# A change to a kernel

A Trainium2 kernel in Tile for eight cores. Each change is traced through the code before it is run; then its result is given, and at the end why.

## The inputs

From the reference program:

~~~python
kernel_name = 'mk_decoder_postln_d1_seqx_r4_33bc7c'
~~~

The reference program's inputs, by name, type and shape, before any split over the cores:

~~~text
x: bfloat16 [16, 256, 256]
ctx_2048: bfloat16 [16, 77, 512]
L0_attn_Wqkv: bfloat16 [256, 768]
L0_attn_Wproj: bfloat16 [256, 256]
L0_attn_bproj: bfloat16 [256]
L0_xattn_w_qkv: bfloat16 [768, 256]
L0_xattn_w_proj: bfloat16 [256, 256]
L0_xattn_b_proj: bfloat16 [256]
L0_ffn_router_w: bfloat16 [8, 256]
L0_ffn_router_b: bfloat16 [8]
L0_ffn_gate_w: bfloat16 [8, 1024, 256]
L0_ffn_up_w: bfloat16 [8, 1024, 256]
L0_ffn_down_w: bfloat16 [8, 256, 1024]
~~~

## The kernel

This version passes the check below.

~~~python
import contextlib
import concourse.bass as bass
import concourse.tile as tile
from concourse import mybir
from concourse.libnrt import PhysicalAddress, get_dma_mask_from_physical, logical_to_physical_core_id
FP32 = mybir.dt.float32
BF16 = mybir.dt.bfloat16
U32 = mybir.dt.uint32
AF = mybir.ActivationFunctionType
ALU = mybir.AluOpType
AX = mybir.AxisListType
B = 2
N = 256
C = 256
H = 16
D = 16
NC = 77
T = 4
E = 8
F = 1024
CAP = 96
MAIN = 64
REM = 32
EPS = 1e-5
NEG = -1e30
GROUPS = [list(range(8))]
def input_shard_spec():
    all8 = ("core_a", "core_b", "hbm")
    return {
        "x": (all8, None, None),
        "ctx_2048": (all8, None, None),
        "L0_ffn_gate_w": (all8, None, None),
        "L0_ffn_up_w": (all8, None, None),
        "L0_ffn_down_w": (all8, None, None),
    }
def first_bits(mask, n):
    out = 0
    for _ in range(n):
        low = mask & -mask
        assert low, "too few engines"
        out |= low
        mask ^= low
    return out
def bc(ap, pos, n):
    v = ap.unsqueeze(pos)
    shape = list(v.shape)
    shape[pos] = n
    return v.to_broadcast(shape)
def kernel(tc, ins, outs):
    nc = tc.nc
    ins = {k: v[tuple(slice(None) for _ in v.shape)] for k, v in ins.items()}
    x, ctx = ins["x"], ins["ctx_2048"]
    out = outs[0][:, :, :]
    wqkv, wproj, bproj = ins["L0_attn_Wqkv"], ins["L0_attn_Wproj"], ins["L0_attn_bproj"]
    wqkv2, wproj2, bproj2 = ins["L0_xattn_w_qkv"], ins["L0_xattn_w_proj"], ins["L0_xattn_b_proj"]
    rw, rb = ins["L0_ffn_router_w"], ins["L0_ffn_router_b"]
    gw, uw, dw = ins["L0_ffn_gate_w"], ins["L0_ffn_up_w"], ins["L0_ffn_down_w"]
    with contextlib.ExitStack() as ctxs, tc.sbuf_pool(name="sb", bufs=1) as sb, tc.psum_pool(name="ps", bufs=1) as ps, \
         tc.manual_schedule(engines={mybir.EngineType.PE, mybir.EngineType.Activation}):
        def tl(name, shape, dt=BF16, tag=None, bufs=1):
            return sb.tile(shape, dt, name=name, tag=tag or name, bufs=bufs)
        def bank(tag, shape, dt=FP32):
            return ps.tile(shape, dt, name=tag, tag=tag, bufs={"sc": 2, "av": 2, "m": 2}[tag])
        queue = []
        now = [0]
        def later(n, fn):
            queue.append((now[0] + n, len(queue), fn))
        def tick():
            now[0] += 1
            while True:
                due = [q for q in queue if q[0] <= now[0]]
                if not due:
                    return
                q = min(due, key=lambda q: q[:2])
                queue.remove(q)
                q[2]()
        def flush():
            while queue:
                tick()
        x_sb = [tl(f"x_sb{b}", [128, 2, C]) for b in range(B)]
        w_qkv = tl("w_qkv", [128, 2, 768])
        nc.sync.dma_start(x_sb[0][:], x[0].rearrange("(u p) c -> p u c", p=128))
        nc.scalar.dma_start(w_qkv[:], wqkv.rearrange("(k p) c -> p k c", p=128))
        nc.sync.dma_start(x_sb[1][:], x[1].rearrange("(u p) c -> p u c", p=128))
        raw = tl("raw", [128, 6144])
        gw_n = raw[:, 0:2048].rearrange("p (k c) -> p k c", c=C)
        uw_n = raw[:, 2048:4096].rearrange("p (k c) -> p k c", c=C)
        dw_n = raw[:, 4096:6144].rearrange("p (k c) -> p k c", c=F)
        nc.sync.dma_start(gw_n, gw.rearrange("e (k p) c -> p (e k) c", p=128))
        nc.scalar.dma_start(uw_n, uw.rearrange("e (k p) c -> p (e k) c", p=128))
        nc.sync.dma_start(dw_n, dw.rearrange("e (k p) c -> p (e k) c", p=128))
        w_proj = tl("w_proj", [128, 2, C])
        nc.scalar.dma_start(w_proj[:], wproj.rearrange("(k p) c -> p k c", p=128))
        bp_bc = tl("bp_bc", [128, C])
        nc.sync.dma_start(bp_bc[:], bproj.partition_broadcast(128))
        w2_n = tl("w2_n", [128, 6, C])
        nc.sync.dma_start(w2_n[:], wqkv2.rearrange("(k p) c -> p k c", p=128))
        ctx_sb = tl("ctx_sb", [NC, B, 512])
        nc.sync.dma_start(ctx_sb[:], ctx.rearrange("b m c -> m b c"))
        wp2_n = tl("wp2_n", [128, 2, C])
        nc.sync.dma_start(wp2_n[:], wproj2.rearrange("(k p) c -> p k c", p=128))
        bp2_bc = tl("bp2_bc", [128, C])
        nc.sync.dma_start(bp2_bc[:], bproj2.partition_broadcast(128))
        rw_n = tl("rw_n", [E, C])
        nc.sync.dma_start(rw_n[:], rw)
        rb_n = tl("rb_n", [1, E])
        nc.sync.dma_start(rb_n[:], rb.unsqueeze(0))
        ones = tl("ones", [128, 128])
        nc.vector.memset(ones[:], 1.0)
        warm = bank("av", [128, 512])
        for _ in range(20):
            nc.tensor.matmul(warm[:, 0:128], ones[:], ones[:], start=True, stop=True)
        ident = tl("ident", [128, 128])
        nc.gpsimd.affine_select(out=ident[:], in_=ones[:], pattern=[[-1, 128]], compare_op=ALU.is_equal,
                                fill=0.0, base=0, channel_multiplier=1)
        hmask = tl("hmask", [128, 8, 64])
        nc.gpsimd.memset(hmask[:], 1.0)
        nc.gpsimd.affine_select(out=hmask[:], in_=hmask[:], pattern=[[-16, 8], [0, 64]], compare_op=ALU.is_ge,
                                fill=0.0, base=0, channel_multiplier=1)
        nc.gpsimd.affine_select(out=hmask[:], in_=hmask[:], pattern=[[16, 8], [0, 64]], compare_op=ALU.is_ge,
                                fill=0.0, base=15, channel_multiplier=-1)
        identf = tl("identf", [128, 128], FP32)
        nc.gpsimd.tensor_copy(identf[:], ident[:])
        onesf = tl("onesf", [1, 128], FP32)
        nc.gpsimd.memset(onesf[:], 1.0)
        rb_f = tl("rb_f", [1, E], FP32)
        nc.gpsimd.tensor_copy(rb_f[:], rb_n[:])
        neghalf = tl("neghalf", [128, 1], FP32)
        nc.gpsimd.memset(neghalf[:], -0.5)
        KS = [0, 56, 120, 176]
        band = tl("band", [80, 4, 64])
        nc.gpsimd.memset(band[:], 0.0)
        for j in range(4):
            off = KS[j] - 64 * j
            nc.gpsimd.affine_select(out=band[:, j, :], in_=band[:, j, :], pattern=[[1, 64]], compare_op=ALU.is_ge,
                                    fill=NEG, base=8 - off, channel_multiplier=-1)
            nc.gpsimd.affine_select(out=band[:, j, :], in_=band[:, j, :], pattern=[[-1, 64]], compare_op=ALU.is_ge,
                                    fill=NEG, base=8 + off, channel_multiplier=1)
        v1 = [tl(f"v1{b}", [80, 4, H, 17]) for b in range(B)]
        v2 = [tl(f"v2{b}", [128, 2, H, 17]) for b in range(B)]
        ve = tl("ve", [NC, B, H, 17])
        for t_ in (v1[0], v1[1], v2[0], v2[1], ve):
            nc.gpsimd.memset(t_[:].rearrange("p a h e -> p (a h) e")[:, :, 16:17], 1.0)
        upper = tl("upper", [128, 128])
        nc.gpsimd.affine_select(out=upper[:], in_=ones[:], pattern=[[1, 128]], compare_op=ALU.is_gt,
                                fill=0.0, base=0, channel_multiplier=-1)
        iota_e = tl("iota_e", [128, E], FP32)
        nc.gpsimd.iota(iota_e[:], pattern=[[1, E]], base=0, channel_multiplier=0, allow_small_or_imprecise_dtypes=True)
        iota_s = tl("iota_s", [128, CAP])
        nc.gpsimd.iota(iota_s[:], pattern=[[1, CAP]], base=1, channel_multiplier=0, allow_small_or_imprecise_dtypes=True)
        x1b = [tl(f"x1b{b}", [128, 2, C], FP32) for b in range(B)]
        x1h = [tl(f"x1h{b}", [128, 2, C]) for b in range(B)]
        x2h = [tl(f"x2h{b}", [128, 2, C]) for b in range(B)]
        x2l = [tl(f"x2l{b}", [128, 2, C]) for b in range(B)]
        w_gu = tl("w_gu", [128, E, 4096])
        w_dn = tl("w_dn", [128, E, 2048])
        w_mine = tl("w_mine", [128, 6144])
        w2T = tl("w2T", [128, 2, 768])
        wp2T = tl("wp2T", [128, 2, C])
        rwT = tl("rwT", [128, 2, E], FP32)
        keT = tl("keT", [128, 2, B, NC])
        def ln_stats(src):
            st = tl("st", [128, 6], FP32, bufs=4)
            nc.vector.bn_stats(st[:], src)
            mv = tl("mv", [128, 2], FP32, bufs=4)
            nc.vector.bn_aggr(mv[:], st[:])
            rs = tl("rs", [128, 1], FP32, bufs=4)
            nc.vector.tensor_scalar_add(rs[:], mv[:, 1:2], EPS)
            nc.gpsimd.tensor_tensor(rs[:], rs[:], neghalf[:], op=ALU.pow)
            return mv[:, 0:1], rs[:]
        def normalise(eng, dst, src, mr):
            eng.tensor_scalar(dst, src, mr[0], mr[1], op0=ALU.subtract, op1=ALU.mult)
        def broadcast(dst, src):
            with tc.collective(replica_groups=GROUPS, shared_outs=[dst], sems=1) as cc:
                (recv,) = cc.sems
                inc = cc.remote_dma_broadcast_einops(dst, src, remote_sem=recv, repeat="R p f -> S p R f")
                cc.wait_inc(recv, inc, acquire=[dst])
        def to_rank0(cc, sem, dst, src):
            for arm in tc.SwitchCoreId([mybir.EngineType.Pool]):
                rank = arm.logical % 8
                root = logical_to_physical_core_id(arm.logical - rank, arm.node_id_4)
                pa = PhysicalAddress.from_phys(root, node_id=arm.node_id_4)
                mask = first_bits(get_dma_mask_from_physical(int(arm) % 128, root), 8)
                cc.remote_dma(dst[:, rank], src, remote_sem=sem, pid=pa.pnc, routing_id=pa.rid, dma_engine_mask=mask)
                if rank == 0:
                    cc.wait_inc(sem, 64, acquire=[dst])
        def weights():
            for wi, wn in enumerate((gw_n, uw_n)):
                for k in range(2):
                    pt = bank("m", [128, 1024], BF16)
                    for f in range(8):
                        nc.tensor.transpose(pt[:, f * 128:(f + 1) * 128], wn[:, f, k * 128:(k + 1) * 128], ident[:])
                    dst = w_mine[:, wi * 2048 + k * 1024: wi * 2048 + (k + 1) * 1024]
                    (nc.scalar.copy if k else nc.vector.tensor_copy)(dst, pt[:])
                    yield
            broadcast(w_gu[:], w_mine[:, 0:4096])
            for g in range(2):
                pt = bank("m", [128, 1024], BF16)
                for f4 in range(4):
                    f = g * 4 + f4
                    for k in range(2):
                        nc.tensor.transpose(pt[:, f4 * 256 + k * 128: f4 * 256 + (k + 1) * 128],
                                            dw_n[:, k, f * 128:(f + 1) * 128], ident[:])
                dst = w_mine[:, 4096 + g * 1024: 4096 + (g + 1) * 1024]
                (nc.scalar.copy if g else nc.vector.tensor_copy)(dst, pt[:])
                yield
            broadcast(w_dn[:], w_mine[:, 4096:6144])
            yield
        def setup2():
            for b in range(B):
                nc.gpsimd.tensor_copy(ve[:, b, :, 0:16], ctx_sb[:, b, 256:512].rearrange("m (h d) -> m h d", d=16))
            for k in range(2):
                pt = bank("m", [128, 1024], BF16)
                for m in range(6):
                    nc.tensor.transpose(pt[:, m * 128:(m + 1) * 128], w2_n[:, m, k * 128:(k + 1) * 128], ident[:])
                nc.vector.tensor_copy(w2T[:, k, :], pt[:, 0:768])
                yield
            pt = bank("m", [128, 1024], BF16)
            for k in range(2):
                for m in range(2):
                    nc.tensor.transpose(pt[:, k * 256 + m * 128:k * 256 + (m + 1) * 128], wp2_n[:, m, k * 128:(k + 1) * 128], ident[:])
                nc.tensor.transpose(pt[:, 512 + k * 8:512 + k * 8 + 8], rw_n[:, k * 128:(k + 1) * 128], ident[0:E, 0:E])
            nc.vector.tensor_copy(wp2T[:].rearrange("p k c -> p (k c)"), pt[:, 0:512])
            nc.vector.tensor_copy(rwT[:].rearrange("p k c -> p (k c)"), pt[:, 512:528])
            yield
            pt = bank("m", [128, 1024], BF16)
            for a in range(2):
                for b in range(B):
                    o = (a * 2 + b) * 128
                    nc.tensor.transpose(pt[:, o:o + NC], ctx_sb[:, b, a * 128:(a + 1) * 128], ident[0:NC, 0:NC])
            ptv = pt[:, 0:512].rearrange("p (a b m) -> p a b m", a=2, b=2)[:, :, :, 0:NC]
            nc.vector.tensor_copy(keT[:], ptv)
            yield
        def to_T(src):
            xT = tl("xT", [128, 2, 256], bufs=2)
            pt = bank("m", [128, 2, 2, 128], BF16)
            for k in range(2):
                for u in range(2):
                    nc.tensor.transpose(pt[:, k, u, :], src[:, u, k * 128:(k + 1) * 128], ident[:])
            nc.vector.tensor_copy(xT[:], pt[:].rearrange("p k u t -> p k (u t)"))
            return xT
        def project_q(xT, w, b):
            q = tl("q", [128, 2, 256])
            pq = bank("m", [128, 2, 256])
            for a in range(2):
                for k in range(2):
                    nc.tensor.matmul(pq[:, a, :], w[:, k, a * 128:(a + 1) * 128], xT[:, k, :], start=k == 0, stop=k == 1)
            nc.scalar.copy(q[:], pq[:])
            qm_t = tl("qm", [128, 6144], tag="raw") if b else tl("qm", [128, 4096])
            qm = qm_t[:, 0:4096].rearrange("p (a h q) -> p a h q", a=2, h=8)
            for a in range(2):
                nc.vector.tensor_mul(qm[:, a].rearrange("p h (r q) -> p h r q", r=4),
                                     bc(q[:, a, :].rearrange("p (r q) -> p r q", r=4), 1, 8), bc(hmask[:], 2, 4))
            return qm
        def project_k(xT, w):
            kT = tl("kT", [128, 2, 256], bufs=2)
            pq = bank("m", [128, 2, 256])
            for a in range(2):
                for k in range(2):
                    nc.tensor.matmul(pq[:, a, :], w[:, k, 256 + a * 128:256 + (a + 1) * 128], xT[:, k, :], start=k == 0, stop=k == 1)
            nc.scalar.copy(kT[:], pq[:])
            return kT
        def attn_tail(av, w, resid, done):
            avv = av[:, 0:H * 17].rearrange("p (h e) -> p h e", e=17)
            rc = tl("rc", [128, H], FP32, bufs=4)
            nc.vector.reciprocal(rc[:], avv[:, :, 16])
            ao = tl("ao", [128, H, 16], bufs=2)
            nc.vector.tensor_mul(ao[:], avv[:, :, 0:16], bc(rc[:], 2, 16))
            def step2():
                pt = bank("m", [128, 2, 128], BF16)
                for k in range(2):
                    nc.tensor.transpose(pt[:, k, :], ao[:].rearrange("p h d -> p (h d)")[:, k * 128:(k + 1) * 128], ident[:])
                aoT = tl("aoT", [128, 2, 128], bufs=2)
                (nc.vector.tensor_copy if w is wp2T else nc.scalar.copy)(aoT[:], pt[:])
                def step3():
                    pp = bank("m", [128, C])
                    for k in range(2):
                        nc.tensor.matmul(pp[:], aoT[:, k, :], w[:, k, :], start=k == 0, stop=k == 1)
                    y = tl("y", [128, C], FP32, bufs=2)
                    nc.vector.tensor_add(y[:], pp[:], resid)
                    done(y, ln_stats(y[:]))
                later(1, step3)
            later(1, step2)
        def p1_proj(b, st):
            for u in range(2):
                nc.gpsimd.tensor_add(x1b[b][:, u, :], x_sb[b][:, u, :], bp_bc[:])
            xT = to_T(x_sb[b])
            yield
            st["q"] = project_q(xT, w_qkv, b)
            yield
            st["k"] = project_k(xT, w_qkv)
            yield
            for jp in range(2):
                pv = bank("m", [128, 2, 256])
                for j2 in range(2):
                    c0 = KS[jp * 2 + j2]
                    for k in range(2):
                        nc.tensor.matmul(pv[0:80, j2, :], xT[:, k, c0:c0 + 80], w_qkv[:, k, 512:768], start=k == 0, stop=k == 1)
                (nc.vector.tensor_copy if jp else nc.scalar.copy)(
                    v1[b][:, 2 * jp:2 * jp + 2, :, 0:16], pv[0:80].rearrange("p j (h d) -> p j h d", d=16))
                yield
        def p1_attn(b, st):
            qT, kT = st["q"], st["k"]
            for jp in range(2):
                cell = {}
                for blk in range(2):
                    sc = bank("sc", [128, 2, 8, 64])
                    for j2 in range(2):
                        j = jp * 2 + j2
                        nc.tensor.matmul(sc[0:80, j2], kT[:, blk, KS[j]:KS[j] + 80], qT[:, blk, :, 64 * j:64 * j + 64],
                                         start=True, stop=False)
                        nc.tensor.matmul(sc[0:80, j2], ident[0:80, 0:80], bc(band[:, j, :], 1, 8), start=False, stop=True)
                    pT = tl("pT", [128, 1024], bufs=3)
                    pv = pT[0:80].rearrange("p (j h q) -> p j h q", j=2, h=8)
                    nc.scalar.activation(pv, sc[0:80], AF.Exp, scale=0.25)
                    def do_av(blk=blk, pv=pv, jp=jp, cell=cell):
                        if blk == 0:
                            cell["av"] = bank("av", [128, 512])
                        av = cell["av"]
                        for h8 in range(8):
                            h = blk * 8 + h8
                            for j2 in range(2):
                                nc.tensor.matmul(av[64 * j2:64 * j2 + 64, h * 17:(h + 1) * 17], pv[:, j2, h8, :],
                                                 v1[b][:, jp * 2 + j2, h, :], start=True, stop=True, tile_position=(0, 64 * j2))
                        if blk == 1:
                            def done(y, mr, u=jp):
                                normalise(nc.vector, x1h[b][:, u, :], y[:], mr)
                                normalise(nc.vector, x1b[b][:, u, :], y[:], mr)
                                nc.gpsimd.tensor_add(x1b[b][:, u, :], x1b[b][:, u, :], bp2_bc[:])
                            attn_tail(av, w_proj, x1b[b][:, jp, :], done)
                    later(2, do_av)
                    tick()
                    yield
        def p2_proj(b, st):
            x1T = to_T(x1h[b])
            yield
            st["q"] = project_q(x1T, w2T, b)
            yield
            st["k"] = project_k(x1T, w2T)
            yield
            pv = bank("m", [128, 2, 256])
            for u in range(2):
                for k in range(2):
                    nc.tensor.matmul(pv[:, u, :], x1T[:, k, u * 128:(u + 1) * 128], w2T[:, k, 512:768], start=k == 0, stop=k == 1)
            nc.vector.tensor_copy(v2[b][:, :, :, 0:16], pv[:].rearrange("p u (h d) -> p u h d", d=16))
            yield
        def p2_attn(b, st):
            qT, kT = st["q"], st["k"]
            cell = {}
            first = [True, True]
            for kb in range(3):
                kp = NC if kb == 0 else 128
                for blk in range(2):
                    for hh in range(2):
                        sc = bank("sc", [128, 4, 256])
                        lhs = keT[:, blk, b, :] if kb == 0 else kT[:, blk, (kb - 1) * 128:kb * 128]
                        for h2 in range(2):
                            h0 = hh * 4 + h2 * 2
                            nc.tensor.matmul(sc[0:kp, 2 * h2:2 * h2 + 2, :], lhs, qT[:, blk, h0:h0 + 2, :], start=True, stop=True)
                        pT = tl("pT", [128, 1024], bufs=3)
                        nc.scalar.activation(pT[0:kp], sc[0:kp].rearrange("p h q -> p (h q)"), AF.Exp, scale=0.25)
                        def do_av(kb=kb, kp=kp, blk=blk, hh=hh, pT=pT):
                            if not cell:
                                cell["av"] = [bank("av", [128, 512]) for _ in range(2)]
                            for h4 in range(4):
                                h = blk * 8 + hh * 4 + h4
                                vv = ve[:, b, h, :] if kb == 0 else v2[b][:, kb - 1, h, :]
                                for u in range(2):
                                    o = h4 * 256 + u * 128
                                    nc.tensor.matmul(cell["av"][u][:, h * 17:(h + 1) * 17], pT[0:kp, o:o + 128], vv,
                                                     start=first[u], stop=kb == 2, skip_group_check=True)
                                    first[u] = False
                            if kb == 2 and blk == 1 and hh == 1:
                                for u in range(2):
                                    def done(y, mr, u=u):
                                        x2f = tl("x2f", [128, C], FP32, bufs=2)
                                        st["x2f", u] = x2f
                                        normalise(nc.vector, x2f[:], y[:], mr)
                                        nc.gpsimd.tensor_copy(x2h[b][:, u, :], x2f[:])
                                        nc.gpsimd.tensor_sub(x2l[b][:, u, :], x2f[:], x2h[b][:, u, :])
                                    attn_tail(cell["av"][u], wp2T, x1b[b][:, u, :], done)
                        later(2, do_av)
                        tick()
                        yield
        def route(b, st):
            pt = bank("m", [128, 2, 2, 128])
            for u in range(2):
                for k in range(2):
                    nc.tensor.transpose(pt[:, u, k, :], s2[b]["x2f", u][:, k * 128:(k + 1) * 128], identf[:])
            x2T = tl("x2T", [128, 2, 2, 128], FP32)
            (nc.scalar.copy if b else nc.vector.tensor_copy)(x2T[:], pt[:])
            yield
            lgp = bank("m", [128, 2, E])
            for u in range(2):
                nc.tensor.matmul(lgp[:, u, :], onesf[0:1, :], rb_f[:], start=True, stop=False)
                for k in range(2):
                    nc.tensor.matmul(lgp[:, u, :], x2T[:, u, k, :], rwT[:, k, :], start=False, stop=k == 1)
            m8 = tl("m8", [128, 2, 8], FP32)
            i8 = tl("i8", [128, 2, 8], U32)
            for u in range(2):
                nc.vector.max(m8[:, u, :], lgp[:, u, :])
                nc.vector.max_index(i8[:, u, :], m8[:, u, :], lgp[:, u, :])
            oh = tl("oh", [128, 2, 2, E], FP32)
            nc.vector.tensor_tensor(oh[:], bc(bc(iota_e[:], 1, 2), 1, 2), bc(i8[:, :, 0:2], 3, E), op=ALU.is_equal)
            oh1, oh2 = oh[:, :, 0, :], oh[:, :, 1, :]
            A = tl("A", [128, 2, E])
            nc.vector.tensor_add(A[:], oh1, oh2)
            yield
            pos = bank("m", [128, 2, E])
            nc.tensor.matmul(pos[:], upper[:], A[:], start=True, stop=False, skip_group_check=True)
            nc.tensor.matmul(pos[:, 1, :], ones[:], A[:, 0, :], start=False, stop=True, skip_group_check=True)
            posm = tl("posm", [128, 2, E])
            nc.vector.scalar_tensor_tensor(posm[:], pos[:], 1.0, A[:], op0=ALU.add, op1=ALU.mult)
            P_t = tl("P_t", [128, 2, 768], tag="w_qkv")
            Pm = P_t[:, :, 0:512].rearrange("p u (e s) -> p u e s", e=E)
            Pr = P_t[:, :, 512:768].rearrange("p u (e s) -> p u e s", e=E)
            for u in range(2):
                nc.vector.tensor_tensor(Pm[:, u], bc(iota_s[:, 0:MAIN], 1, E), bc(posm[:, u, :], 2, MAIN), op=ALU.is_equal)
                nc.vector.tensor_tensor(Pr[:, u], bc(iota_s[:, MAIN:CAP], 1, E), bc(posm[:, u, :], 2, REM), op=ALU.is_equal)
            d = tl("d", [128, 2], FP32)
            nc.gpsimd.tensor_sub(d[:], m8[:, :, 0], m8[:, :, 1])
            th = tl("th", [128, 2], FP32)
            nc.scalar.activation(th[:], d[:], AF.Tanh, scale=0.5)
            gate = tl("gate", [128, 2, E], FP32)
            nc.gpsimd.tensor_sub(gate[:], oh1, oh2)
            nc.gpsimd.tensor_mul(gate[:], gate[:], bc(th[:], 2, E))
            nc.gpsimd.tensor_add(gate[:], gate[:], A[:])
            gateb = tl("gateb", [128, 2, E])
            nc.gpsimd.tensor_scalar_mul(gateb[:], gate[:], 0.5)
            G_t = tl("G_t", [128, 6, C], tag="w2_n")
            G_v = G_t[:].rearrange("p a c -> p (a c)").rearrange("p (u f) -> p u f", u=2)
            Gm = G_v[:, :, 0:512].rearrange("p u (e s) -> p u e s", e=E)
            Gr = G_v[:, :, 512:768].rearrange("p u (e s) -> p u e s", e=E)
            for u in range(2):
                nc.gpsimd.tensor_mul(Gm[:, u], Pm[:, u], bc(gateb[:, u, :], 2, MAIN))
                nc.gpsimd.tensor_mul(Gr[:, u], Pr[:, u], bc(gateb[:, u, :], 2, REM))
            st["G"] = Gm, Gr
            yield
            xg = tl("xg", [128, 2, E, CAP], bufs=2)
            st["xg"] = xg
            for P, n, s0 in ((Pm, MAIN, 0), (Pr, REM, MAIN)):
                for k in range(2):
                    px = bank("m", [128, E, n])
                    for u in range(2):
                        nc.tensor.matmul(px[:], x2h[b][:, u, k * 128:(k + 1) * 128], P[:, u].rearrange("p e s -> p (e s)"),
                                         start=u == 0, stop=u == 1)
                    (nc.vector.tensor_copy if k else nc.scalar.copy)(xg[:, k, :, s0:s0 + n], px[:])
                    yield
        def weights_T(b, st):
            Gm, Gr = st["G"]
            WT_t = tl("WT", [128, 2, 768], tag="WT" if b else "w2T")
            WT = WT_t[:].rearrange("p a c -> p (a c)").rearrange("p (a c) -> p a c", c=256)
            st["WT"] = WT
            for c in range(6):
                pt = bank("m", [128, 256], BF16)
                for u in range(2):
                    src = Gm[:, u, 2 * c:2 * c + 2, :] if c < 4 else Gr[:, u, 4 * (c - 4):4 * (c - 4) + 4, :]
                    nc.tensor.transpose(pt[:, u * 128:(u + 1) * 128], src.rearrange("p e s -> p (e s)"), ident[:])
                (nc.scalar.copy if b else nc.vector.tensor_copy)(WT[:, c, :], pt[:])
                yield
        def ffn(b, st):
            xg = st["xg"]
            cell = {}
            hts = {}
            def scatter(c, ysb, last):
                if not cell:
                    acc = cell["acc"] = bank("av", [128, 2, C])
                    for s, src in enumerate((x2h[b], x2l[b])):
                        nc.tensor.matmul(acc[:].rearrange("p u c -> p (u c)"), ident[:], src[:].rearrange("p u c -> p (u c)"),
                                         start=s == 0, stop=False, skip_group_check=True)
                for u in range(2):
                    nc.tensor.matmul(cell["acc"][:, u, :], st["WT"][:, c, u * 128:(u + 1) * 128], ysb[:],
                                     start=False, stop=last, skip_group_check=True)
            def down(c):
                es = [2 * c, 2 * c + 1] if c < 4 else range(4 * (c - 4), 4 * (c - 4) + 4)
                s0, n = (0, MAIN) if c < 4 else (MAIN, REM)
                yp = bank("m", [128, C])
                for f in range(8):
                    for q, e in enumerate(es):
                        nc.tensor.matmul(yp[n * q:n * q + n, :], hts[e][:, f, s0:s0 + n],
                                         w_dn[:, e, f * 256:(f + 1) * 256],
                                         start=f == 0, stop=f == 7, tile_position=(0, n * q), skip_group_check=True)
                ysb = tl("ysb", [128, C], bufs=2)
                nc.scalar.copy(ysb[:], yp[:])
                later(1, lambda: scatter(c, ysb, c == 5))
            for e in range(E):
                hT = tl("hT", [128, 8, CAP], bufs=6)
                hts[e] = hT
                for f2 in range(2):
                    gu = bank("sc", [128, 2, 512])
                    guv = gu[:, :, 0:4 * CAP].rearrange("p w (q s) -> p w q s", q=4)
                    for w in range(2):
                        for q in range(4):
                            f = f2 * 4 + q
                            for k in range(2):
                                o = w * 2048 + k * 1024 + f * 128
                                nc.tensor.matmul(guv[:, w, q, :], w_gu[:, e, o:o + 128], xg[:, k, e, :], start=k == 0, stop=k == 1)
                    sg = tl("sg", [128, 4, CAP], bufs=2)
                    nc.scalar.activation(sg[:], guv[:, 0], AF.Silu)
                    nc.vector.tensor_mul(hT[:, 4 * f2:4 * f2 + 4, :], sg[:], guv[:, 1])
                    if f2 == 1 and e % 2:
                        later(2, lambda c=e // 2: down(c))
                    if f2 == 1 and e % 4 == 3:
                        later(3, lambda c=4 + e // 4: down(c))
                    tick()
                    yield
            st["cell"] = cell
        def landing(b, st):
            ev_t = tl(f"every{b}", [128, 6144], tag="raw" if b == 0 else "w_mine")
            st["ev"] = ev = ev_t[:, 0:16 * C].rearrange("p (r f) -> p r f", r=8)
            nc.gpsimd.memset(ev, 0.0)
        def finish(b, st):
            acc = st["cell"]["acc"]
            res = tl("res", [128, 2, C], tag=f"x_sb{b}")
            for u in range(2):
                mr = ln_stats(acc[:, u, :])
                normalise(nc.vector, res[:, u, :], acc[:, u, :], mr)
            ev = st["ev"]
            to_rank0(home, home.sems[b], ev, res[:].rearrange("p t c -> p (t c)"))
            ov = out.rearrange("(r b) (u p) c -> b u p r c", b=2, p=128)
            ev4 = ev.rearrange("p r (t c) -> p r t c", c=C)
            for u in range(2):
                (nc.scalar if b and u else nc.sync).dma_start(ov[b, u], ev4[:, :, u, :])
            yield
        s1, s2, s3 = [{}, {}], [{}, {}], [{}, {}]
        def idle(n):
            for _ in range(n):
                yield
        def take(g, n):
            for _ in range(n):
                next(g)
                yield
        def pairs(g):
            for _ in g:
                next(g, None)
                yield
        def chain(*gs):
            for g in gs:
                yield from g
        def interleave(main, side, per=1):
            for _ in main:
                for _ in range(per):
                    next(side, None)
            for _ in side:
                pass
        def run(g, ticks=False):
            for _ in g:
                if ticks:
                    tick()
        run(p1_proj(0, s1[0]))
        interleave(p1_attn(0, s1[0]), weights(), 2)
        run(chain(p1_proj(1, s1[1]), setup2()), ticks=True)
        a1 = p1_attn(1, s1[1])
        next(a1), next(a1)
        interleave(a1, p2_proj(0, s2[0]), 2)
        interleave(p2_attn(0, s2[0]), chain(idle(8), p2_proj(1, s2[1])))
        r0, r1 = route(0, s3[0]), route(1, s3[1])
        interleave(p2_attn(1, s2[1]), chain(idle(6), take(r0, 3)))
        dummy = tl("dummy", [128, 1], FP32)
        nc.scalar.activation(dummy[:], neghalf[:], AF.Silu)
        run(r0)
        w0, w1 = weights_T(0, s3[0]), weights_T(1, s3[1])
        for b in range(B):
            landing(b, s3[b])
        home = ctxs.enter_context(tc.collective(replica_groups=GROUPS, shared_outs=[s3[0]["ev"], s3[1]["ev"]], sems=2))
        interleave(ffn(0, s3[0]), chain(idle(3), pairs(w0), idle(2), take(r1, 2), idle(1), take(r1, 1), idle(1), pairs(r1)))
        interleave(ffn(1, s3[1]), chain(pairs(w1), idle(2), finish(0, s3[0])))
        flush()
        run(finish(1, s3[1]))
        ctxs.close()
~~~

## The check

Each version is built for the chip and then run in the instruction-level simulator with its race detector on. The run must end, and the outputs must be finite and agree with the reference within bounds. A version can fail by a data race, a semaphore race, a deadlock, NaN or inf, wrong values, a read of memory that it has not written, or a refusal by the build. The simulator fills memory that was never written with NaN and refuses most reads of bytes that still belong to an earlier tile. Tile gives a tile its slot at its first write; tiles of one tag take their slots in the order in which the code first writes them, while other ready work may be reordered; a deadlock over slots is found when the kernel is built.

## Change 1, to the kernel above

~~~diff
--- before.py
+++ after.py
@@ -121,10 +121,6 @@
                                 fill=0.0, base=15, channel_multiplier=-1)
         identf = tl("identf", [128, 128], FP32)
         nc.gpsimd.tensor_copy(identf[:], ident[:])
-        onesf = tl("onesf", [1, 128], FP32)
-        nc.gpsimd.memset(onesf[:], 1.0)
-        rb_f = tl("rb_f", [1, E], FP32)
-        nc.gpsimd.tensor_copy(rb_f[:], rb_n[:])
         neghalf = tl("neghalf", [128, 1], FP32)
         nc.gpsimd.memset(neghalf[:], -0.5)
         KS = [0, 56, 120, 176]
@@ -150,7 +146,7 @@
         nc.gpsimd.iota(iota_s[:], pattern=[[1, CAP]], base=1, channel_multiplier=0, allow_small_or_imprecise_dtypes=True)
         x1b = [tl(f"x1b{b}", [128, 2, C], FP32) for b in range(B)]
         x1h = [tl(f"x1h{b}", [128, 2, C]) for b in range(B)]
-        x2h = [tl(f"x2h{b}", [128, 2, C]) for b in range(B)]
+        x2h = [tl(f"x2h{b}", [128, 2, C], tag=f"x1h{b}") for b in range(B)]
         x2l = [tl(f"x2l{b}", [128, 2, C]) for b in range(B)]
         w_gu = tl("w_gu", [128, E, 4096])
         w_dn = tl("w_dn", [128, E, 2048])
@@ -264,13 +260,13 @@
             avv = av[:, 0:H * 17].rearrange("p (h e) -> p h e", e=17)
             rc = tl("rc", [128, H], FP32, bufs=4)
             nc.vector.reciprocal(rc[:], avv[:, :, 16])
-            ao = tl("ao", [128, H, 16], bufs=2)
+            ao = tl("ao", [128, H, 16], bufs=3)
             nc.vector.tensor_mul(ao[:], avv[:, :, 0:16], bc(rc[:], 2, 16))
             def step2():
                 pt = bank("m", [128, 2, 128], BF16)
                 for k in range(2):
                     nc.tensor.transpose(pt[:, k, :], ao[:].rearrange("p h d -> p (h d)")[:, k * 128:(k + 1) * 128], ident[:])
-                aoT = tl("aoT", [128, 2, 128], bufs=2)
+                aoT = tl("aoT", [128, 2, 128], bufs=4)
                 (nc.vector.tensor_copy if w is wp2T else nc.scalar.copy)(aoT[:], pt[:])
                 def step3():
                     pp = bank("m", [128, C])
@@ -315,7 +311,7 @@
                     nc.scalar.activation(pv, sc[0:80], AF.Exp, scale=0.25)
                     def do_av(blk=blk, pv=pv, jp=jp, cell=cell):
                         if blk == 0:
-                            cell["av"] = bank("av", [128, 512])
+                            cell["av"] = bank("m" if b else "av", [128, 512])
                         av = cell["av"]
                         for h8 in range(8):
                             h = blk * 8 + h8
@@ -392,7 +388,7 @@
             yield
             lgp = bank("m", [128, 2, E])
             for u in range(2):
-                nc.tensor.matmul(lgp[:, u, :], onesf[0:1, :], rb_f[:], start=True, stop=False)
+                nc.tensor.matmul(lgp[:, u, :], ones[0:1, :], rb_n[:], start=True, stop=False)
                 for k in range(2):
                     nc.tensor.matmul(lgp[:, u, :], x2T[:, u, k, :], rwT[:, k, :], start=False, stop=k == 1)
             m8 = tl("m8", [128, 2, 8], FP32)
@@ -462,14 +458,16 @@
             xg = st["xg"]
             cell = {}
             hts = {}
-            def scatter(c, ysb, last):
+            ys_t = tl("ys", [128, 4096], tag="qm")
+            ys = ys_t[:, 0:6 * C].rearrange("p (a c) -> p a c", c=C)
+            def scatter(c, last):
                 if not cell:
                     acc = cell["acc"] = bank("av", [128, 2, C])
                     for s, src in enumerate((x2h[b], x2l[b])):
                         nc.tensor.matmul(acc[:].rearrange("p u c -> p (u c)"), ident[:], src[:].rearrange("p u c -> p (u c)"),
                                          start=s == 0, stop=False, skip_group_check=True)
                 for u in range(2):
-                    nc.tensor.matmul(cell["acc"][:, u, :], st["WT"][:, c, u * 128:(u + 1) * 128], ysb[:],
+                    nc.tensor.matmul(cell["acc"][:, u, :], st["WT"][:, c, u * 128:(u + 1) * 128], ys[:, c, :],
                                      start=False, stop=last, skip_group_check=True)
             def down(c):
                 es = [2 * c, 2 * c + 1] if c < 4 else range(4 * (c - 4), 4 * (c - 4) + 4)
@@ -480,9 +478,11 @@
                         nc.tensor.matmul(yp[n * q:n * q + n, :], hts[e][:, f, s0:s0 + n],
                                          w_dn[:, e, f * 256:(f + 1) * 256],
                                          start=f == 0, stop=f == 7, tile_position=(0, n * q), skip_group_check=True)
-                ysb = tl("ysb", [128, C], bufs=2)
-                nc.scalar.copy(ysb[:], yp[:])
-                later(1, lambda: scatter(c, ysb, c == 5))
+                nc.scalar.copy(ys[:, c, :], yp[:])
+                if b:
+                    later(1, lambda: scatter(c, c == 5))
+                elif c == 5:
+                    later(1, lambda: [scatter(i, i == 5) for i in range(6)])
             for e in range(E):
                 hT = tl("hT", [128, 8, CAP], bufs=6)
                 hts[e] = hT
@@ -495,9 +495,16 @@
                             for k in range(2):
                                 o = w * 2048 + k * 1024 + f * 128
                                 nc.tensor.matmul(guv[:, w, q, :], w_gu[:, e, o:o + 128], xg[:, k, e, :], start=k == 0, stop=k == 1)
-                    sg = tl("sg", [128, 4, CAP], bufs=2)
-                    nc.scalar.activation(sg[:], guv[:, 0], AF.Silu)
-                    nc.vector.tensor_mul(hT[:, 4 * f2:4 * f2 + 4, :], sg[:], guv[:, 1])
+                    hv = hT[:, 4 * f2:4 * f2 + 4, :]
+                    if exps[0]:
+                        sg = tl("sg", [128, 4, CAP], FP32, bufs=2)
+                        nc.scalar.activation(sg[:], guv[:, 0], AF.Tanh, scale=0.5)
+                        nc.vector.scalar_tensor_tensor(sg[:], sg[:], 1.0, guv[:, 0], op0=ALU.add, op1=ALU.mult)
+                        nc.vector.scalar_tensor_tensor(hv, sg[:], 0.5, guv[:, 1], op0=ALU.mult, op1=ALU.mult)
+                    else:
+                        sg = tl("sgb", [128, 4, CAP], tag="sg", bufs=2)
+                        nc.scalar.activation(sg[:], guv[:, 0], AF.Silu)
+                        nc.vector.tensor_mul(hv, sg[:], guv[:, 1])
                     if f2 == 1 and e % 2:
                         later(2, lambda c=e // 2: down(c))
                     if f2 == 1 and e % 4 == 3:
@@ -528,6 +535,12 @@
                 yield
         def take(g, n):
             for _ in range(n):
+                next(g)
+                yield
+        exps = [True]
+        def halves(g, n):
+            for _ in range(n):
+                yield
                 next(g)
                 yield
         def pairs(g):
@@ -550,20 +563,25 @@
         run(p1_proj(0, s1[0]))
         interleave(p1_attn(0, s1[0]), weights(), 2)
         run(chain(p1_proj(1, s1[1]), setup2()), ticks=True)
+        run(p2_proj(0, s2[0]))
         a1 = p1_attn(1, s1[1])
-        next(a1), next(a1)
-        interleave(a1, p2_proj(0, s2[0]), 2)
-        interleave(p2_attn(0, s2[0]), chain(idle(8), p2_proj(1, s2[1])))
+        interleave(p2_attn(0, s2[0]), chain(idle(8), take(a1, 1), idle(1), take(a1, 1)))
         r0, r1 = route(0, s3[0]), route(1, s3[1])
-        interleave(p2_attn(1, s2[1]), chain(idle(6), take(r0, 3)))
-        dummy = tl("dummy", [128, 1], FP32)
-        nc.scalar.activation(dummy[:], neghalf[:], AF.Silu)
-        run(r0)
         w0, w1 = weights_T(0, s3[0]), weights_T(1, s3[1])
+        run(a1)
+        tick(), tick()
+        next(r0)
+        tick(), tick()
+        next(r0)
+        run(p2_proj(1, s2[1]))
+        next(r0)
         for b in range(B):
             landing(b, s3[b])
         home = ctxs.enter_context(tc.collective(replica_groups=GROUPS, shared_outs=[s3[0]["ev"], s3[1]["ev"]], sems=2))
-        interleave(ffn(0, s3[0]), chain(idle(3), pairs(w0), idle(2), take(r1, 2), idle(1), take(r1, 1), idle(1), pairs(r1)))
+        f0 = ffn(0, s3[0])
+        interleave(p2_attn(1, s2[1]), chain(idle(1), pairs(r0), halves(f0, 4)))
+        exps[0] = False
+        interleave(f0, chain(pairs(w0), idle(3), take(r1, 2), idle(1), take(r1, 1), idle(1), pairs(r1)))
         interleave(ffn(1, s3[1]), chain(pairs(w1), idle(2), finish(0, s3[0])))
         flush()
         run(finish(1, s3[1]))
~~~

### Trace

1. Hunks in order.
 - `onesf` and `rb_f` go; `lgp` takes `ones[0:1, :]` and `rb_n[:]`.
 - `x2h[b]` moves to tag `x1h{b}`; `ao` gets 3 slots, `aoT` 4.
 - `p1_attn(1)` takes its `av` bank from tag `m`.
 - `ysb` becomes `ys` under tag `qm`; for b=0 all scatters run after `down(5)`.
 - `sg` becomes FP32 with Tanh while `exps[0]`; `sgb` keeps Silu on tag `sg`.
 - `exps` and `halves` are added and the driver is reordered: `p2_proj(0)` before `a1`, `landing` and `home` before `p2_attn(1)`, four steps of `ffn(0)` inside `p2_attn(1)`.

2. Router bias. `ones` and `rb_n` are BF16, both at partition 0, written by memset and DMA near the top. `rb_f` was a copy of `rb_n`, so the value is the same. The product goes to FP32 PSUM with start=True, and the FP32 matmuls then add to it. No use of `onesf` or `rb_f` remains. Closed.

3. Does `p2_proj(0)` read a complete `x1h[0]`? A tail needs 2+1+1 ticks after its exp. `run(chain(p1_proj(1), setup2()), ticks=True)` gives 5+4 = 9 ticks, so both `done` calls precede `to_T(x1h[0])`. Live queries: `p1_proj(1)` holds `raw`, `p2_proj(0)` takes `qm`, whose old reader `p1_attn(0)` has ended. `kT` has two slots: the third tile replaces that of `p1_proj(0)`, while `a1` keeps the second. `w2T` and `keT` come from `setup2`, already emitted. Closed.

4. Ticks through `p2_attn(0)`, starting at 0. The side generator gives `a1` its first step after main step 9 and its second after step 11. The AV order is: step 9 at tick 10, a1 jp0 blk0 at 11, steps 10 and 11 at 12 and 13, a1 jp0 blk1 at 14, step 12 at 15, a1 jp1 blk0 at 16, blk1 at 17. This is first-in first-out with a lag of two, so three `pT` slots suffice: each exp waits only for an AV already ahead on PE.

5. Can the `av` tile under `m` starve the other `m` tiles? For jp0 it is live from tick 11 to 14 with only score matmuls and AV matmuls of the other batch between, none of which takes an `m` tile. For jp1, the queue keys put its allocation first at tick 16, then pt u0, pt u1, and pp of a1 jp0; at tick 17, pp u0 and pp u1 come before a1's last AV. Five `m` tiles thus pass through the one remaining slot. Each is freed by a DVE copy or add that does not depend on the held `av`. Slots come from a free pool, so the second can be reused repeatedly while the first is held.

6. Resources of those five. `ao`: a1 jp0, u0 and u1 are live together at tick 15, because the p2 AV runs ahead of a1's step2; three slots match. `aoT`: three live, four slots. `y` has two slots; y for u1 waits on y of a1 jp0, freed by its two normalises, which need only the Pool `pow`. Nothing there waits for the held `av`, so no cycle appears. The a1 `av` tile is [128,512] FP32, 2 KiB, one bank. Each AV is a single start=True matmul, so clearing written-bits costs no accumulation.

7. `next(r0)` after tick 18: it needs `st["x2f", u]` of batch 0. Both step3 calls ran at tick 17. Tick 18 is a1 jp1 step2, 19 its step3, then `x1h[1]` is complete at tick 19, before `run(p2_proj(1))`. Closed by the four explicit ticks.

8. `x2h` over `x1h`. `x2h[0]` is first written in `done` at tick 17; the last read of `x1h[0]` is the transpose in `p2_proj(0)`. `x2h[1]` is written in the tail of `p2_attn(1)`, after `p2_proj(1)`. Both reads precede in code.

9. `landing(0)` takes tag `raw` while `qm` of `p2_proj(1)`, also `raw`, is read by `p2_attn(1)`, emitted later. Deadlock? The Pool memset must wait for the score matmuls of `p2_attn(1)`. What do these need? `kT`, `keT`, `qm`, the `sc` slots and the exps. Interleaved work on PE needs `xg`, from `P` and `x2h[0]`, and `w_gu`, all of whose Pool work is emitted before `landing`. The later Pool work (`pow`, `x2h[1]`) belongs to tails after the last score. So even with Pool held in code order behind the memset, the scores finish and release `raw`. `home` waits on the memset likewise; its first sender is `finish(0)`. The internals of the collective's entry are not printed. `ev1` on `w_mine` waits only for the broadcasts' sends.

10. Steps of `p2_attn(1)`, 12 side calls: 1 idle, 2 and 3 `pairs(r0)` (four `xg` copies), then `halves` calls `f0` at 5, 7, 9 and 11. `xg` is complete before the first gate matmul, and `f0` covers e=0 and 1. The `sc` tiles alternate in PE order and each is freed by ACT or DVE readers. `av` holds both p2 banks; `down(0)` uses only `m`, and scatter for b=0 waits for `down(5)`, so `acc` is not requested while those banks are needed. That closes the `av` question.

11. FFN algebra: (tanh(z/2)+1)·z·0.5·up equals silu(z)·up. Each `scalar_tensor_tensor` has one PSUM tensor and one SBUF tensor; the Trainium skill's PSUM page allows at most one PSUM input for VectorE. Tiles `sg` and `sgb` share the slots of tag `sg`, sized to the larger. `exps` is assigned before any generator reads it.

12. `ys`: every c fills 128 rows (2×64 or 4×32) and 256 columns. With ffn(0)'s last step at n, `down(3)` runs at n+2, `down(5)` at n+3, all scatters at n+4. ffn(1)'s first `down` is registered at n+4 and runs at n+6, so it reuses `qm` after those reads. `finish(0)` starts at side call 6, after `acc` is set, and `st["cell"]` is set when `f0` ends. `hT` e=6 needs `down(0)` and `down(4)`; the latter runs at e=4's last tick. Closed.

13. `r1` starts at side call 7 of the remaining 12 `f0` steps, after p2's tails (at most four ticks). `w0` has read `G` before `r1` rewrites tag `w2_n`; WT(0) on `w2T` follows `p2_proj(1)`. Data growth in SBUF is 512+1024+1536 bytes against at least 3600 removed.

14. Nothing found fails. The riskiest access is the `av` tile under `m`, closed by free-pool slot reuse in steps 5 and 6; next is the early `landing(0)`, closed because no score matmul needs later Pool work. The forecast is that it passes.

Verdict before the run: it passes the check (chance of passing: 75 in 100).

### Result

The version passed the check.

## Why change 1 passed

A near version deadlocked:

~~~text
concourse.bass_interp.DeadlockException: Deadlock detected!
Tile m_831 (needed by I-832, InstMatmult from kernel.py::274) is waiting for a slot of tag 'm' (without tag= or offset=, a tile's tag is its name) of pool 'ps' (bufs=2); all of that tag's slots are held by m_804, m_826.
Tile aoT_829 (needed by I-830, InstTensorCopy from kernel.py::270) is waiting for a slot of tag 'aoT' (without tag= or offset=, a tile's tag is its name) of pool 'sb' (bufs=2); all of that tag's slots are held by aoT_795, aoT_824.
If the tiles on a line above must be live at the same time, raise bufs= for their tag or give some of them another tag.
[cut]
~~~

From that version to this one:

~~~diff
--- before.py
+++ after.py
@@ -147,5 +147,5 @@
         x1b = [tl(f"x1b{b}", [128, 2, C], FP32) for b in range(B)]
         x1h = [tl(f"x1h{b}", [128, 2, C]) for b in range(B)]
-        x2h = [tl(f"x2h{b}", [128, 2, C]) for b in range(B)]
+        x2h = [tl(f"x2h{b}", [128, 2, C], tag=f"x1h{b}") for b in range(B)]
         x2l = [tl(f"x2l{b}", [128, 2, C]) for b in range(B)]
         w_gu = tl("w_gu", [128, E, 4096])
@@ -261,5 +261,5 @@
             rc = tl("rc", [128, H], FP32, bufs=4)
             nc.vector.reciprocal(rc[:], avv[:, :, 16])
-            ao = tl("ao", [128, H, 16], bufs=2)
+            ao = tl("ao", [128, H, 16], bufs=3)
             nc.vector.tensor_mul(ao[:], avv[:, :, 0:16], bc(rc[:], 2, 16))
             def step2():
@@ -267,5 +267,5 @@
                 for k in range(2):
                     nc.tensor.transpose(pt[:, k, :], ao[:].rearrange("p h d -> p (h d)")[:, k * 128:(k + 1) * 128], ident[:])
-                aoT = tl("aoT", [128, 2, 128], bufs=2)
+                aoT = tl("aoT", [128, 2, 128], bufs=4)
                 (nc.vector.tensor_copy if w is wp2T else nc.scalar.copy)(aoT[:], pt[:])
                 def step3():
~~~

The tightest place is tick 16 in `run(a1)`. First the `av` bank of `p1_attn(1)`, jp1, takes one `m` slot and keeps it past its last AV at tick 17, until the DVE has read it. The queue then emits step2 of u0, step2 of u1, and only afterwards step3 of a1 jp0, so three `aoT` tiles are live with one `m` slot circulating.

With `bufs=2` the near version closed a cycle. The held names fit it: counted on from `aoT_795`, a1 jp0's tile, one number per tile or instruction in emission order, `m_804` is that `av`, `aoT_824` u0's tile and `m_826` u1's `pt`. The copy into `aoT_829` waits for an `aoT` slot, so `m_826` stays held. `aoT_795` is released only by step3's matmul, which needs `m_831`, for which no `m` slot is free.

`aoT = tl("aoT", [128, 2, 128], bufs=4)` cuts it: u1's copy proceeds, its `pt` frees the slot, `pp` of a1 jp0 gets it, and the chain drains before the held `av` ends. Three slots suffice by this count; that was not run. The other two changed lines touch `ao` and `x2h`, which the printed part of the message does not name.

The deciding rule, from the message: tiles that must be live at once need as many slots in their tag. The queue order is from the code.

On a chip. No chip run of this version is shown, and a pass in the simulator leaves that open.

The trace in hindsight. The forecast was right. Step 6 decided it, with "three live, four slots", resting on the allocation order in step 5. That order recounts correctly: `av` of jp1, `pt` u0, `pt` u1, `pp` of a1 jp0 at tick 16, then both p2 `pp` tiles at tick 17 before a1's last AV. Step 9 left the entry of `home` to unprinted code; the pass settles that the early `landing` causes no deadlock in this build. It also settles the doubt over slots of `m`, `ao`, `y` and `hT`.

To carry over. When a long-lived PSUM tile is moved into a two-slot tag, replay the deferred queue tick by tick and count the live tiles of every tag that the short-lived tiles must be copied into, since a full SBUF tag can pin the one remaining bank.
